# A change to a kernel

A Trainium2 kernel in raw Bass. Each change is traced through the code before it is run; then its result is given, and at the end why.

## The reference

~~~python
import numpy as np
import jax
import jax.numpy as jnp
def _softmax(x, axis=-1):
    return jax.nn.softmax(x, axis=axis)
def _gelu(x):
    return jax.nn.gelu(x, approximate=True)
def _silu(x):
    return jax.nn.silu(x)
def _sigmoid(x):
    return jax.nn.sigmoid(x)
def _layernorm(x, axis=-1, eps=1e-05):
    m = jnp.mean(x, axis=axis, keepdims=True)
    v = jnp.var(x, axis=axis, keepdims=True)
    return (x - m) / jnp.sqrt(v + eps)
def _scatter_add(tgt, idx, src, axis=0):
    return tgt.at[idx].add(src)
def _segment_sum(src, seg, n):
    return jax.ops.segment_sum(src, seg, n)
kernel_name = 'mk_prb_d1_jaxref_r4_d58d8e'
def setup_inputs(seed: int=0):
    np.random.seed(seed)
    _w = jnp.asarray
    def _L0_attn_setup():
        import jax, jax.numpy as jnp
        import numpy as np
        D_MODEL = 256
        N_HEADS = 16
        D_HEAD = D_MODEL // N_HEADS
        SEQ = 1024
        BATCH = 1
        key = jax.random.key(seed)
        kx, kq, kk, kv, ko = jax.random.split(key, 5)
        scale = (1.0 / D_MODEL) ** 0.5
        return {'x': jax.random.normal(kx, (BATCH, SEQ, D_MODEL), dtype=jnp.float32), 'W_Q': jax.random.normal(kq, (D_MODEL, D_MODEL), dtype=jnp.float32) * scale, 'W_K': jax.random.normal(kk, (D_MODEL, D_MODEL), dtype=jnp.float32) * scale, 'W_V': jax.random.normal(kv, (D_MODEL, D_MODEL), dtype=jnp.float32) * scale, 'W_o': jax.random.normal(ko, (D_MODEL, D_MODEL), dtype=jnp.float32) * scale}
    _L0_attn_in = _L0_attn_setup()
    def _L0_ffn_setup():
        import jax, jax.numpy as jnp
        import numpy as np
        E = 16
        F_C = 2.0
        D = 256
        I = 4 * D
        IS = 2 * D
        B, S = (4, 256)
        key = jax.random.key(seed)
        ks = jax.random.split(key, 8)
        w = 0.02
        return {'hidden_states': jax.random.normal(ks[0], (B, S, D), dtype=jnp.float32), 'gate_w': jax.random.normal(ks[1], (E, D), dtype=jnp.float32) * w, 'Wg': jax.random.normal(ks[2], (E, I, D), dtype=jnp.float32) * w, 'Wu': jax.random.normal(ks[3], (E, I, D), dtype=jnp.float32) * w, 'Wd': jax.random.normal(ks[4], (E, D, I), dtype=jnp.float32) * w, 'Sg': jax.random.normal(ks[5], (IS, D), dtype=jnp.float32) * w, 'Su': jax.random.normal(ks[6], (IS, D), dtype=jnp.float32) * w, 'Sd': jax.random.normal(ks[7], (D, IS), dtype=jnp.float32) * w}
    _L0_ffn_in = _L0_ffn_setup()
    _d = {'L0_attn_x': _L0_attn_in['x'], 'L0_attn_W_Q': _L0_attn_in['W_Q'], 'L0_attn_W_K': _L0_attn_in['W_K'], 'L0_attn_W_V': _L0_attn_in['W_V'], 'L0_attn_W_o': _L0_attn_in['W_o'], 'L0_ffn_gate_w': _L0_ffn_in['gate_w'], 'L0_ffn_Wg': _L0_ffn_in['Wg'], 'L0_ffn_Wu': _L0_ffn_in['Wu'], 'L0_ffn_Wd': _L0_ffn_in['Wd'], 'L0_ffn_Sg': _L0_ffn_in['Sg'], 'L0_ffn_Su': _L0_ffn_in['Su'], 'L0_ffn_Sd': _L0_ffn_in['Sd']}
    _x0 = _d['L0_attn_x']
    _d['L0_attn_x'] = jax.random.normal(jax.random.fold_in(jax.random.key(seed), 1), (1, 4096, 256), dtype=_x0.dtype)
    del _x0
    return _d
def reference(L0_attn_x, L0_attn_W_Q, L0_attn_W_K, L0_attn_W_V, L0_attn_W_o, L0_ffn_gate_w, L0_ffn_Wg, L0_ffn_Wu, L0_ffn_Wd, L0_ffn_Sg, L0_ffn_Su, L0_ffn_Sd):
    def _L0_attn_ref(x, W_Q, W_K, W_V, W_o):
        import jax, jax.numpy as jnp
        import numpy as np
        D_MODEL = 256
        N_HEADS = 16
        D_HEAD = D_MODEL // N_HEADS
        SEQ = 1024
        BATCH = 1
        B, S, _ = x.shape
        def heads(w):
            return (x @ w).reshape(B, S, N_HEADS, D_HEAD).transpose(0, 2, 1, 3)
        Q, K, V = (heads(W_Q), heads(W_K), heads(W_V))
        scores = jnp.einsum('bhqd,bhkd->bhqk', Q, K) / D_HEAD ** 0.5
        causal = jnp.triu(jnp.full((S, S), -jnp.inf, dtype=scores.dtype), k=1)
        scores = scores + causal
        probs = jax.nn.softmax(scores, axis=-1)
        out = jnp.einsum('bhqk,bhkd->bhqd', probs, V)
        out = out.transpose(0, 2, 1, 3).reshape(B, S, D_MODEL)
        return out @ W_o
    def _L0_ffn_ref(hidden_states, gate_w, Wg, Wu, Wd, Sg, Su, Sd):
        import jax, jax.numpy as jnp
        import numpy as np
        E = 16
        F_C = 2.0
        D = 256
        I = 4 * D
        IS = 2 * D
        B, S = (4, 256)
        b, s, d = hidden_states.shape
        T = b * s
        C = int(T * F_C / E)
        flat_x = hidden_states.reshape(T, d)
        logits = flat_x @ gate_w.T
        scores = jax.nn.softmax(logits, axis=-1).T
        topk_weight, topk_idx = jax.lax.top_k(scores, C)
        xg = flat_x[topk_idx]
        g = jnp.einsum('ecd,eid->eci', xg, Wg)
        u = jnp.einsum('ecd,eid->eci', xg, Wu)
        h = jax.nn.gelu(g, approximate=False) * u
        eo = jnp.einsum('eci,edi->ecd', h, Wd)
        eo = eo * topk_weight[..., None]
        flat_out = jnp.zeros_like(flat_x).at[topk_idx.reshape(-1)].add(eo.reshape(-1, d))
        out = flat_out.reshape(b, s, d)
        sg = hidden_states @ Sg.T
        su = hidden_states @ Su.T
        shared = jax.nn.gelu(sg, approximate=False) * su @ Sd.T
        return out + shared
    x = L0_attn_x
    xn = _layernorm(x, axis=-1)
    x = x + _L0_attn_ref(xn, L0_attn_W_Q, L0_attn_W_K, L0_attn_W_V, L0_attn_W_o) + _L0_ffn_ref(xn, L0_ffn_gate_w, L0_ffn_Wg, L0_ffn_Wu, L0_ffn_Wd, L0_ffn_Sg, L0_ffn_Su, L0_ffn_Sd)
    return x
_drawn_inputs = setup_inputs
def setup_inputs(seed=0):
    import zlib
    import numpy as np
    out = dict(_drawn_inputs(seed))
    spreads = {}
    factors = {'L0_ffn_gate_w': 8.0,
     'L0_ffn_Wg': 8.0,
     'L0_ffn_Wu': 8.0,
     'L0_ffn_Wd': 8.0,
     'L0_attn_W_Q': 8.0,
     'L0_attn_W_K': 8.0,
     'L0_attn_W_V': 8.0,
     'L0_attn_W_o': 8.0,
     'L0_ffn_Sg': 8.0,
     'L0_ffn_Su': 8.0,
     'L0_ffn_Sd': 8.0}
    for name, (base, spread) in spreads.items():
        noise = np.random.default_rng([zlib.crc32(name.encode()), seed]).standard_normal(out[name].shape)
        drawn = base * np.exp(spread * noise) if base else spread * noise
        out[name] = jnp.asarray(drawn.astype(out[name].dtype))
    for name, factor in factors.items():
        out[name] = (out[name] * factor).astype(out[name].dtype)
    return out
~~~

## The kernel

This version passes the check below. Parts that the changes do not touch are left out, as marked.

~~~python
import concourse.bass as bass
from concourse import mybir
from contextlib import ExitStack
F32 = mybir.dt.float32
F32R = mybir.dt.float32r
BF16 = mybir.dt.bfloat16
I32 = mybir.dt.int32
U32 = mybir.dt.uint32
ACT = mybir.ActivationFunctionType
ALU = mybir.AluOpType
AX = mybir.AxisListType
P = 128
T = 4096
D = 256
DC = D // P
H = 16
DH = D // H
# ... lines 18 to 22 left out
GT = 512
NG = T // GT
TG = GT // P
VW = 32
HG = 4
NHG = H // HG
TERMS = [(0, 0), (0, 1), (1, 0)]
KR = len(TERMS) * DH
KM = KR + 2
HALF = P // 2
# ... lines 33 to 38 left out
    def sb(self, name, shape, dt=F32):
        return self.ctx.enter_context(self.nc.sbuf_tensor(name, shape, dt))
    def bank(self, name, dt=F32, n=1):
        return self.ctx.enter_context(self.nc.psum_tensor(name, [P, 512 * n], dt))
    def sem(self, name):
        return self.ctx.enter_context(self.nc.semaphore(name))
class Chain:
    def __init__(self, eng, sem, per=0, i=0):
        self.eng, self.sem, self.n, self.first = eng, sem, 0, (i * per if per else 0)
# ... lines 48 to 52 left out
    def done(self):
# ... lines 54 to 57 left out
def constants(nc, k):
    k.identf = k.sb("identf", [P, P])
    k.half = [k.sb(f"half{n}", [P, P], BF16) for n in range(2)]
    k.before = k.sb("before", [P, P], BF16)
    k.onesf = k.sb("onesf", [P, P])
    k.onesb = k.sb("onesb", [P, P], BF16)
    k.maskqk = [k.sb(f"maskqk{n}", [P, P], BF16) for n in range(2)]
    k.maskkq = [k.sb(f"maskkq{n}", [P, P], BF16) for n in range(2)]
    s = k.sem("s_const")
    with nc.Block() as block:
        @block.gpsimd
        def _(eng):
# ... lines 70 to 77 left out
            ]:
                eng.affine_select(out=buf[:, :], in_=buf[:, :], pattern=[[st, P]], compare_op=op, fill=fill,
                                  base=base, channel_multiplier=ch).then_inc(s, 1)
            for i in range(2):
                rows = slice(i * HALF, (i + 1) * HALF)
                eng.wait_ge(s, len(fills) + 2 + 6 * i)
                for n in range(2):
# ... lines 85 to 88 left out
                    ]:
                        eng.affine_select(out=buf[rows, :], in_=buf[rows, :], pattern=[[st, P]], compare_op=op,
                                          fill=fill, base=ch * n * HALF, channel_multiplier=ch).then_inc(s, 1)
def project(nc, k, x, wq, wk, wv, gate, shared):
    ctx = ExitStack()
    c = Core(nc, ctx)
    with ctx:
        X = [c.sb(f"p_x{s}", [P, TG, D]) for s in range(2)]
# ... lines 97 to 119 left out
        s_hi, s_lo = (c.sem(f"p_{n}") for n in ("hi", "lo"))
# ... lines 121 to 126 left out
        with nc.Block() as block:
            @block.sync
            def _(eng):
                for s in range(2):
                    eng.dma_start(X[s][:, :, :], xg[s]).then_inc(s_x[s], 16)
# ... lines 132 to 135 left out
                def load(g, s):
                    wait_alone(k, eng, s_xn, g - 1)
                    eng.dma_start(X[s][:, :, :], xg[g]).then_inc(s_x[s], 16)
# ... lines 139 to 174 left out
            def _(eng):
# ... lines 176 to 180 left out
                base = ch.n
                NORM = TG + 1 + 5
                def norm(i, s):
# ... lines 184 to 194 left out
                    eng.tensor_scalar(VE[:, :], MV[:, :, 1], EPS, None, ALU.add).then_inc(s_ve, 1)
# ... lines 196 to 221 left out
                def rest(i, s):
# ... lines 223 to 247 left out
            def _(eng):
# ... lines 249 to 254 left out
                def rows(i, s):
                    g = 2 * i + s
                    eng.wait_ge(s_tr, g + 1)
                    eng.wait_ge(s_xst[s], 16 * i + 16)
                    for d in range(DC):
                        eng.copy(XS[s][:, d, :], pT[d][:, :]).then_inc(s_xs, 1)
# ... lines 261 to 280 left out
            def _(eng):
# ... lines 282 to 316 left out
class Scores:
    def __init__(self, k):
# ... lines 319 to 334 left out
        self.s_d, self.s_lg, self.s_exp, self.s_dq, self.s_st, self.s_io = (
            k.sem(f"r_{n}") for n in ("d", "lg", "exp", "dq", "sst", "io"))
    def gpsimd(self, eng):
        k = self.k
        eng.iota(k.IOTA[:, :], [[1, 32]], base=0, channel_multiplier=0, allow_small_or_imprecise_dtypes=True)
        eng.iota(k.PCOL[:, :], [[1, 1]], base=0, channel_multiplier=1, allow_small_or_imprecise_dtypes=True)
        eng.iota(k.TROW[:, :], [[P, NT]], base=0, channel_multiplier=0, allow_small_or_imprecise_dtypes=True)
# ... lines 342 to 345 left out
    def scalar(self, eng):
        eng.wait_ge(self.s_lg, 1)
        eng.activation(self.k.SC[:, :, :], self.k.SC[:, :, :], ACT.Exp).then_inc(self.s_exp, 1)
    def sync(self, eng):
        eng.wait_ge(self.s_st, 1)
        eng.dma_start(self.k.table.rearrange("(t p) w -> p t w", p=P)[:, :, D:TW],
                      self.ST[:, :, :]).then_inc(self.s_dq, 16)
    def vector(self, eng):
# ... lines 354 to 357 left out
        ch(eng.tensor_reduce(MX[:, :], by_t, AX.X, ALU.max))
        eng.tensor_tensor(SC[:, :, :], SC[:, :, :], wide, ALU.subtract).then_inc(self.s_lg, 1)
        eng.wait_ge(self.s_exp, 1)
        ch(eng.tensor_reduce(MX[:, :], by_t, AX.X, ALU.add))
        ch(eng.reciprocal(MX[:, :], MX[:, :]))
        ch(eng.tensor_tensor(SC[:, :, :], SC[:, :, :], wide, ALU.mult))
        eng.tensor_copy(ST[:, :, :], by_t).then_inc(self.s_st, 1)
# ... lines 365 to 367 left out
def count(eng, k, step):
    step(eng.tensor_tensor(k.CAND[:, :], k.TH[:, :], k.BIT[:, :], ALU.bitwise_or))
    step(eng.tensor_tensor(k.GE[:, :, :], k.SC[:, :, :],
                           k.CAND[:, :, None].bitcast(F32).to_broadcast([P, E, NT]), ALU.is_ge))
    eng.tensor_reduce(k.CN[:, :], k.GE[:, :, :], AX.X, ALU.add).then_inc(k.s_cn, 1)
# ... lines 373 to 388 left out
class Lists:
# ... lines 390 to 410 left out
    def slots_dve(self, eng, banks):
# ... lines 412 to 417 left out
        for S, tot in ((self.SA, banks[0]), (self.SE, banks[2])):
            ch(eng.tensor_tensor_scan(flat(S), flat(k.RUN), tot[:, :], 0.0, ALU.mult, ALU.add))
        ch(eng.tensor_copy(self.N[:, :], self.SA[:, :, NT - 1]))
        for S, tot, loc in ((self.SA, *banks[0:2]), (self.SE, *banks[2:4])):
            ch(eng.tensor_tensor(flat(S), flat(S), tot[:, :], ALU.subtract))
            ch(eng.tensor_tensor(flat(S), flat(S), loc[:, :], ALU.add))
        ch(eng.tensor_tensor(self.SE[:, :, :], self.SE[:, :, :],
                             self.N[:, :, None].to_broadcast([P, E, NT]), ALU.add))
        for S, M in ((self.SA, self.ABV), (self.SE, self.EQU)):
            ch(eng.scalar_tensor_tensor(flat(S), flat(S), -float(T), flat(M), ALU.add, ALU.mult))
        ch(eng.scalar_tensor_tensor(flat(self.SLI), flat(self.SA), float(T), flat(self.SE), ALU.add, ALU.add))
# ... lines 429 to 434 left out
    def slots_pe(self, eng, banks, acc):
        k, flat = self.k, lambda b: b[:, :, :].rearrange("p e t -> p (e t)")
        for n, (ps, w, m) in enumerate(zip(banks, (k.onesb, k.before) * 2, (self.ABV,) * 2 + (self.EQU,) * 2)):
# ... lines 438 to 460 left out
    def finish_pe(self, eng, acc, out):
# ... lines 462 to 466 left out
        for f in range(4):
            for a in range(2):
                col = 32 * f + 16 * a
                last = eng.matmul(out[0:16, f * P:(f + 1) * P], k.identf[:, col:col + 16],
# ... lines 471 to 480 left out
        eng.wait_ge(self.s_ids, 1)
        eng.dma_start(self.k.idx.rearrange("e (h l) -> h e l", l=32),
                      self.IDU[:, :].rearrange("h (e l) -> h e l", l=32)).then_inc(self.s_dq, 16)
        eng.wait_ge(self.s_dq, 16)
def attend(nc, k, shared):
    ctx = ExitStack()
    c = Core(nc, ctx)
# ... lines 488 to 494 stand in the diff
    START = [sum(BLOCKS[:t]) for t in range(len(TILES) + 1)]
    ALL = START[-1]
    BLOCK = [(t, b) for t in range(len(TILES)) for b in range(BLOCKS[t])]
    with ctx:
# ... lines 499 to 508 stand in the diff
        pM = [c.bank(f"a_pm{n}") for n in range(BANKS)]
        pS = [c.bank(f"a_ps{n}") for n in range(HEADS)]
        pO = c.bank("a_po")
        s_kv = [[c.sem(f"a_kv{p}{n}") for n in range(NQ)] for p in range(2)]
# ... lines 513 to 543 stand in the diff
            for t in range(LAST + 1):
# ... lines 545 to 594 stand in the diff
        KV = 16 * (2 * len(TERMS) + 1)
        QS = 16 * 2 * len(TERMS)
        MS = 16 * 2 * 2
        with nc.Block() as block:
            @block.sync
            def _(eng):
                def fetch_q(t):
                    g, j = TILES[t]
                    for n, (tq, _) in enumerate(TERMS):
                        for i in range(2):
                            row = i * HALF + n * DH
                            eng.dma_start(QT[t % SLOTS][row:row + DH, :, :].bitcast(F32),
                                          qv[0, tq, i, :, 2 * g:2 * g + 2, j * GT:(j + 1) * GT]
                                          ).then_inc(s_q[t % SLOTS], 16)
                def fetch_kv(g, n):
                    for m, (_, tk) in enumerate(TERMS):
                        for i in range(2):
                            row = i * HALF + m * DH
                            eng.dma_start(KT[g % 2][row:row + DH, :, n * GT:(n + 1) * GT].bitcast(F32),
                                          qv[1, tk, i, :, 2 * g:2 * g + 2, n * GT:(n + 1) * GT]
                                          ).then_inc(s_kv[g % 2][n], 16)
                    eng.dma_start(V[g % 2][:, n * NB:(n + 1) * NB, :],
                                  vv[:, n * NB:(n + 1) * NB, g * HG * VW:(g + 1) * HG * VW]
                                  ).then_inc(s_kv[g % 2][n], 16)
                def store_rows(t):
                    g, j = TILES[t]
                    eng.wait_ge(s_mf, BANKS + AT["out", t] + 1)
                    eng.dma_start(av[:, j * NB:(j + 1) * NB, g * HG * DH:(g + 1) * HG * DH],
                                  AN[t % 2][:, :, :]).then_inc(s_as[t % 2], 16)
                def store_max(t):
                    eng.wait_ge(s_mf, BANKS + AT["max", t] + 1)
                    for n in range(2):
# ... lines 627 to 633 stand in the diff
                        fetch_q(n)
                    eng.wait_ge(s_one, 2 * n + 2)
                    fetch_kv(0, n)
                for t in range(LAST + 1):
                    if ("max", t) not in IN:
                        store_max(t)
                for n, w in enumerate(shared):
                    eng.dma_start(k.WSH[n][:, :, 1, :].bitcast(F32),
                                  w.rearrange("(c p) n -> p c n", p=P)).then_inc(s_ws, 16)
# ... lines 643 to 659 stand in the diff
                store_rows(LAST)
                for t in range(2):
                    eng.wait_ge(s_as[t], 16 * (LAST + 1) // 2)
                for t in range(LAST + 1 - SLOTS, LAST + 1):
                    eng.wait_ge(s_q[t % SLOTS], QS * (t // SLOTS + 1))
                    eng.wait_ge(s_nq[t % SLOTS], MS * (t // SLOTS + 1))
                for p in range(2):
                    for n in range(NQ):
                        eng.wait_ge(s_kv[p][n], KV * NHG // 2)
            @block.gpsimd
            def _(eng):
                for p in range(2):
                    for n in range(NQ):
                        for i in range(2):
                            eng.memset(KT[p][i * HALF + 2 * DH:i * HALF + KM, :, n * GT:(n + 1) * GT].bitcast(F32),
                                       1.0).then_inc(s_one, 1)
                            eng.wait_ge(s_one, 2 * (p * NQ + n) + i + 1)
                soft.gpsimd(eng)
                eng.wait_ge(s_ws, 16 * len(shared))
                for n in range(len(shared)):
                    eng.tensor_copy(k.WSH[n][:, :, 0, :], k.WSH[n][:, :, 1, :].bitcast(F32)).then_inc(s_wh, 1)
                    eng.wait_ge(s_wh, n + 1)
# ... lines 682 to 699 stand in the diff
                                      ALU.subtract).then_inc(s_mf, 1)
                def bit(n, ps):
                    eng.tensor_scalar(k.MK[:, :], ps[:, 0:E], CAP - 0.5, None, ALU.is_ge).then_inc(s_mf, 1)
                    eng.wait_ge(s_mf, BANKS + AT["bit", n] + 1)
                    step = Chain(eng, k.s_bis, 4, n)
                    step(eng.copy_predicated(k.TH[:, :], k.MK[:, :], k.CAND[:, :]))
                    count(eng, k, step)
                    step.done()
                def rows(t, ps):
                    v = ps[:, :].rearrange("p (b h w) -> p b h w", b=NB, w=VW)
                    if t > 1:
                        eng.wait_ge(s_as[t % 2], 16 * (t // 2))
                    eng.reciprocal(RD[t % 2][:, :, :], v[:, :, :, DH]).then_inc(s_rd, 1)
                    eng.wait_ge(s_rd, t + 1)
                    eng.tensor_tensor(AN[t % 2][:, :, :].rearrange("p b (h d) -> p b h d", h=HG), v[:, :, :, 0:DH],
                                      RD[t % 2][:, :, :, None].to_broadcast([P, NB, HG, DH]),
                                      ALU.mult).then_inc(s_mf, 1)
                for n, u in enumerate(USES):
                    ps = pM[n % BANKS]
                    eng.wait_ge(s_mb, n + 1)
                    if u[0] == "unit":
                        unit(u, ps)
                    elif u[0] == "max":
                        maxima(u[1], ps)
                    elif u[0] == "bit":
                        bit(u[1], ps)
                    else:
# ... lines 727 to 765 stand in the diff
                    return eng.transpose(ps[0:HG * NB, 0:P], NM[t % 2][:, :], k.identf[:, :])
                def bit(n, ps):
                    eng.wait_ge(k.s_cn, n + 1)
                    return eng.matmul(ps[:, 0:E], k.onesf[:, :], k.CN[:, :], start=True, stop=True)
                def rows(t, ps):
                    eng.wait_ge(s_ev, t + 1)
                    for r in range(NB):
                        last = eng.transpose(ps[:, r * P:(r + 1) * P], OT[t % 2][:, r * P:(r + 1) * P], k.identf[:, :])
                    return last
                def use(u):
                    n = AT[u]
                    ps = pM[n % BANKS]
                    if n >= BANKS:
                        eng.wait_ge(s_mf, n + 1)
                    if u[0] == "unit":
                        last = unit(u, ps)
                    elif u[0] == "max":
                        last = maxima(u[1], ps)
                    elif u[0] == "bit":
                        last = bit(u[1], ps)
# ... lines 786 to 836 stand in the diff
def low(eng, parts, whole):
    return eng.tensor_tensor(parts[1], whole, parts[0].bitcast(F32), ALU.subtract)
def mix(nc, k, x, wo, sg, su, sd, out):
    ctx = ExitStack()
    c = Core(nc, ctx)
    IC = IS // P
    WG, WU, WD, WO = range(4)
    with ctx:
        W = k.WSH
        XP = [c.sb(f"m_xp{s}", [P, DC, 2, GT], F32R) for s in range(2)]
        X = [c.sb(f"m_x{s}", [P, TG, D]) for s in range(2)]
        XT = [c.sb(f"m_xt{s}", [P, DC, GT]) for s in range(2)]
        A = [c.sb(f"m_a{s}", [P, TG, D]) for s in range(2)]
        AT = c.sb("m_at", [P, DC, 2, GT], F32R)
        O = [c.sb(f"m_o{s}", [P, TG, D]) for s in range(2)]
        G = [c.sb(f"m_g{n}", [P, GT]) for n in range(2)]
        HF = [c.sb(f"m_hf{n}", [P, GT]) for n in range(2)]
        HP = [c.sb(f"m_hp{n}", [P, 2, GT], F32R) for n in range(4)]
# ... lines 855 to 858 left out
        pO = [c.bank(f"m_po{n}") for n in range(2)]
        lists = Lists(c, k)
        sums = [pG[1], pU[1], *pO]
# ... lines 862 to 870 left out
        with nc.Block() as block:
            @block.sync
            def _(eng):
                def fetch(g, s):
                    eng.dma_start(XT[s][:, :, :].rearrange("p d n -> p (d n)"), k.xt[g]).then_inc(s_xin[s], 16)
                    eng.dma_start(A[s][:, :, :], ag[g]).then_inc(s_in[s], 16)
                    eng.dma_start(X[s][:, :, :], xg[g]).then_inc(s_in[s], 16)
# ... lines 878 to 889 left out
                lists.finish_sync(eng)
# ... lines 891 to 895 left out
            def _(eng):
# ... lines 897 to 910 left out
            def _(eng):
                with eng.Fori(0, NG // 2) as i:
                    for s in range(2):
                        g = 2 * i + s
                        for ic in range(IC):
                            m = IC * g + ic
                            if ic < DC:
                                eng.wait_ge(s_t, DC * g + ic + 1)
                                eng.copy(AT[:, ic, HIGH, :], pT[:, :]).then_inc(s_ah, 1)
# ... lines 920 to 923 left out
                            eng.copy(HP[ic % 4][:, HIGH, :], HF[ic % 2][:, :]).then_inc(s_hh, 1)
            @block.vector
            def _(eng):
                def group(i, s):
                    g = 2 * i + s
                    for ic in range(IC):
                        m = IC * g + ic
                        if ic < DC:
                            eng.wait_ge(s_ah, DC * g + ic + 1)
                            low(eng, (AT[:, ic, HIGH, :], AT[:, ic, LOW, :]), pT[:, :]).then_inc(s_al, 1)
# ... lines 934 to 939 left out
                        lists.rows_dve(eng, m, ic % 2)
# ... lines 941 to 943 left out
                    for t in range(TG):
                        eng.tensor_tensor(O[s][:, t, :], X[s][:, t, :],
                                          pO[t // 2][:, (t % 2) * D:(t % 2 + 1) * D],
                                          ALU.add).then_inc(s_oe, 1)
                lists.slots_dve(eng, sums)
# ... lines 949 to 951 left out
                lists.finish_dve(eng, pI, pT)
            @block.tensor
            def _(eng):
                def product(ps, lhs, rhs, terms, first=True, last=True):
                    n = [(d, a, b) for d in terms for a, b in PAIRS]
                    for q, (d, a, b) in enumerate(n):
                        ins = eng.matmul(ps, lhs(d, a), rhs(d, b), start=first and q == 0,
                                         stop=last and q == len(n) - 1, skip_group_check=True)
                    return ins
                def up(g, s, ic):
                    eng.wait_ge(s_h, IC * g + ic + 1)
                    for w, ps in ((WG, pG), (WU, pU)):
                        last = product(ps[ic % 2][:, :], lambda d, a: W[w][:, d, a, ic * P:(ic + 1) * P],
                                       lambda d, b: XP[s][:, d, b, :], range(DC))
                    last.then_inc(s_gu, 1)
                def rows(lhs, rhs, terms, first, last):
                    for t in range(TG):
                        ins = product(pO[t // 2][:, (t % 2) * D:(t % 2 + 1) * D],
                                      lambda d, a: lhs(d, a)[:, t * P:(t + 1) * P], rhs, terms,
                                      first and t % 2 == 0, last)
                    return ins
# ... lines 973 to 976 left out
                lists.slots_pe(eng, sums, pI)
                def group(i, s):
                    g = 2 * i + s
                    eng.wait_ge(s_in[s], 32 * i + 32)
                    for d in range(DC):
# ... lines 982 to 988 left out
                        if d == 1:
                            eng.wait_ge(lists.s_slot, 1)
# ... lines 991 to 993 left out
                    rows(lambda d, a: AT[:, d, a, :], lambda d, b: W[WO][:, d, b, :], range(DC), True, False)
# ... lines 995 to 1005 left out
def experts(nc, k, wg, wu, wd, out):
# ... lines 1007 to 1010 left out
    with ctx:
# ... lines 1012 to 1026 left out
        pO = [c.bank(f"e_po{n}") for n in range(2)]
        s_w = [c.sem(f"e_sw{s}") for s in range(2)]
        s_iy = [c.sem(f"e_siy{s}") for s in range(2)]
        s_t, s_xh, s_xl, s_w4, s_sc, s_add = (c.sem(f"e_{n}") for n in ("t", "sxh", "sxl", "w4", "sc", "add"))
# ... lines 1031 to 1034 left out
        rows = out.rearrange("a t d -> (a t) d")
# ... lines 1036 to 1044 left out
        with nc.Block() as block:
            @block.sync
            def _(eng):
# ... lines 1048 to 1069 left out
            def _(eng):
                with eng.Fori(0, E // 2) as i:
                    for s in range(2):
# ... lines 1073 to 1078 left out
                        for t in range(TG):
                            eng.indirect_dma_start(out=rows, out_offset=bass.IndirectOffsetOnAxis(
                                ap=IY[s][:, t:t + 1], axis=0), in_=Y[s][t][:, :], in_offset=None,
                                compute_op=ALU.add).then_inc(s_sc, 16)
# ... lines 1083 to 1087 left out
            def _(eng):
                def high_gate_up(i, s, ic):
# ... lines 1090 to 1093 left out
                    eng.copy(WGUP[:, ic, HIGH, :, :], gate_up(s, ic)).then_inc(s_guh, 1)
                def high_down(i, s, ic):
                    eng.copy(WDP[:, ic, HIGH, :], WD[s][:, ic, :]).then_inc(s_dh, 1)
                def tokens(e, s, d):
                    if d == 0:
                        eng.wait_ge(s_t, e + 1)
                    eng.copy(XT[s][:, d, HIGH, :], pT[d][:, :]).then_inc(s_xh, 1)
# ... lines 1101 to 1105 left out
                with eng.Fori(0, E // 2) as i:
                    for s in range(2):
                        e = 2 * i + s
                        for ic in range(IC):
# ... lines 1110 to 1115 left out
                            eng.copy(HP[ic % 4][:, HIGH, :], HF[ic % 2][:, :]).then_inc(s_hh, 1)
# ... lines 1117 to 1121 left out
            def _(eng):
# ... lines 1123 to 1167 left out
            def _(eng):
# ... lines 1169 to 1266 left out
~~~

## The check

Each version is built for the chip and then run in the instruction-level simulator with its race detector on. The run must end, and the outputs must be finite and agree with the reference within bounds. A version can fail by a data race, a semaphore race, a deadlock, NaN or inf, wrong values, a read of memory that it has not written, or a refusal by the build. The simulator fills memory that was never written with NaN and refuses most reads of bytes that still belong to an earlier tile.

## Change 1, to the kernel above

~~~diff
--- before.py
+++ after.py
@@ -488,7 +488,7 @@
     NQ = T // GT
     NB = TG
     NKB = T // P
-    BANKS, HEADS, SLOTS = 4, 3, 8
+    BANKS, HEADS, SLOTS, PBUF = 4, 3, 7, 3
     TILES = [(g, j) for g in range(NHG) for j in (range(NQ) if g % 2 == 0 else range(NQ - 1, -1, -1))]
     LAST = len(TILES) - 1
     BLOCKS = [NB * (j + 1) for _, j in TILES]
@@ -499,10 +499,10 @@
         KT = [c.sb(f"a_k{n}", [HALF + KM, 2, T], F32R) for n in range(2)]
         QT = [c.sb(f"a_q{n}", [HALF + KM, 2, GT], F32R) for n in range(SLOTS)]
         V = [c.sb(f"a_v{n}", [P, NKB, HG * VW]) for n in range(2)]
-        PR = [c.sb(f"a_p{n}", [P, HG, GT]) for n in range(2)]
+        PR = [c.sb(f"a_p{n}", [P, HG, GT]) for n in range(PBUF)]
         MP = [c.sb(f"a_mp{n}", [P, HG * NB, NQ]) for n in range(2)]
         NM = [c.sb(f"a_nm{n}", [P, HG * NB]) for n in range(2)]
-        NMX = [c.sb(f"a_nb{n}", [HG * NB, 2, P], F32R) for n in range(SLOTS)]
+        NMX = [c.sb(f"a_nb{n}", [HG * NB, 2, P], F32R) for n in range(2)]
         OT = [c.sb(f"a_ot{n}", [P, GT]) for n in range(2)]
         RD = [c.sb(f"a_rd{n}", [P, NB, HG]) for n in range(2)]
         AN = [c.sb(f"a_an{n}", [P, NB, HG * DH]) for n in range(2)]
@@ -513,31 +513,79 @@
         s_q = [c.sem(f"a_sq{n}") for n in range(SLOTS)]
         s_nq = [c.sem(f"a_nq{n}") for n in range(SLOTS)]
         s_one, s_mb, s_mf, s_nm, s_sp = (c.sem(f"a_{n}") for n in ("one", "mb", "mf", "snm", "sp"))
-        s_st, s_ex, s_pv, s_ev, s_rd = (c.sem(f"a_{n}") for n in ("st", "ex", "pv", "ev", "srd"))
+        s_st, s_ex, s_sel, s_pv, s_ev, s_rd = (c.sem(f"a_{n}") for n in ("st", "ex", "sel", "pv", "ev", "srd"))
         s_as = [c.sem(f"a_as{n}") for n in range(2)]
         s_ws, s_wh, s_wl = (c.sem(f"a_{n}") for n in ("sws", "wh", "wl"))
         soft = k.soft
-        SPAN = 4
+        SPAN = 5
         BITS = 32
-        UNITS = [[("unit", t, a, r, kc, i) for kc in range(j + 1) for a in range(2) for r in range(NB) for i in range(2)]
-                 for t, (_, j) in enumerate(TILES)]
-        def columns(u):
-            _, t, a, r, kc, i = u
+        CHUNK = 3 * P
+        def columns(t, r, kc):
             return GT if kc < TILES[t][1] else (r + 1) * P
+        def units(t):
+            out = []
+            for kc in range(TILES[t][1] + 1):
+                for r in range(NB):
+                    both = 2 * columns(t, r, kc) <= GT
+                    out += [("unit", t, heads, r, kc, i) for heads in ([(0, 1)] if both else [(0,), (1,)]) for i in range(2)]
+            return out
+        UNITS = [units(t) for t in range(LAST + 1)]
         def skipped(blk):
             t, b = BLOCK[blk]
             return max(0, b - NB * TILES[t][1]) * P
+        def diagonal(blk):
+            t, b = BLOCK[blk]
+            return b >= NB * TILES[t][1]
         def cost(u):
-            return columns(u) + 62 if u[0] == "unit" else {"max": 700, "out": 900, "bit": 2000}[u[0]]
+            if u[0] == "unit":
+                return len(u[2]) * columns(u[1], u[3], u[4]) + 62
+            return {"max": 700, "out": 900, "bit": 2000}[u[0]]
+        def windows():
+            todo = []
+            for blk in range(ALL):
+                both = 2 * (GT - skipped(blk)) <= GT
+                todo.append([("score", blk, heads, i) for heads in ([(0, 1)] if both else [(0,), (1,)]) for i in range(2)])
+            out, issued, blk, pv, col = [], {}, 0, 0, skipped(0)
+            while pv < ALL:
+                items, pieces, room = [], [], CHUNK
+                while blk < ALL and len(items) < HEADS and (blk < pv + PBUF):
+                    items.append((blk, len(todo[blk]) - 1))
+                    todo[blk].pop()
+                    if not todo[blk]:
+                        issued[blk] = len(out)
+                        blk += 1
+                short = blk < ALL and len(items) < HEADS
+                while pv < ALL and pv in issued and (room > 0 or short):
+                    if issued[pv] + 1 + diagonal(pv) > len(out) and not short and blk < ALL:
+                        break
+                    end = min(GT, col + max(room, P) // P * P)
+                    pieces.append((pv, col, end))
+                    room -= end - col
+                    col = end
+                    if col == GT:
+                        tile = BLOCK[pv][0]
+                        pv += 1
+                        short = False
+                        if pv < ALL:
+                            col = skipped(pv)
+                            if BLOCK[pv][0] != tile:
+                                break
+                out.append((items, pieces))
+            return out
+        WINDOWS = windows()
+        BEGIN = {BLOCK[blk][0]: n for n, (items, _) in reversed(list(enumerate(WINDOWS))) for blk, _ in items}
+        OVER = {BLOCK[blk][0]: n for n, (_, pieces) in enumerate(WINDOWS) for blk, _, end in pieces}
         def plan():
-            others = [[] for _ in range(ALL)]
+            n = len(WINDOWS)
+            others = [[] for _ in range(n)]
             for t in range(LAST):
-                others[START[t + 1] + 2].append(("out", t))
-            for n in range(BITS):
-                others[START[-1] - 140 + 4 * n].append(("bit", n))
-            length = [400 + 3.4 * (GT - skipped(b)) for b in range(ALL)]
-            at = [sum(length[:b]) for b in range(ALL + 1)]
-            due = [START[t] - SPAN for t in range(LAST + 1)]
+                others[OVER[t] + 1].append(("out", t))
+            for b in range(BITS):
+                others[BEGIN[LAST] - 5 * (BITS - b)].append(("bit", b))
+            length = [100 + sum(60 + GT - skipped(blk) for blk, _ in items) / 2 + sum(2 * (y - x) for _, x, y in pieces)
+                      for items, pieces in WINDOWS]
+            at = [sum(length[:w]) for w in range(n + 1)]
+            due = [BEGIN[t] - SPAN for t in range(LAST + 1)]
             first = [u for t in range(LAST + 1) if due[t] <= 0 for u in UNITS[t] + [("max", t)]]
             rest = [u for t in range(LAST + 1) if due[t] > 0 for u in UNITS[t] + [("max", t)]]
             goals = []
@@ -545,50 +593,57 @@
                 if due[t] > 0:
                     done = sum(cost(u) for u in rest if u[1] <= t) + sum(cost(u) for ls in others[:due[t]] for u in ls)
                     goals.append((at[due[t]], done))
-            lists, done = [], 0
-            for b in range(ALL):
-                rate = max([(y - done) / (x - at[b]) for x, y in goals if x > at[b]], default=0)
-                room = rate * length[b] - sum(cost(u) for u in others[b])
-                done += sum(cost(u) for u in others[b])
+            lists, done, owed = [], 0, 0
+            for w in range(n):
+                rate = max([(y - done) / (x - at[w]) for x, y in goals if x > at[w]], default=0)
+                room = rate * length[w] - sum(cost(u) for u in others[w])
+                done += sum(cost(u) for u in others[w])
                 lists.append([])
                 while rest and room >= cost(rest[0]) / 2:
                     t = rest[0][1]
-                    if t >= SLOTS and b < START[t - SLOTS + 1] + 4:
+                    if t >= SLOTS and w < BEGIN[t - SLOTS + 1] + 5:
                         break
                     room -= cost(rest[0])
                     done += cost(rest[0])
-                    lists[b].append(rest.pop(0))
-                lists[b] += others[b]
-                lists[b].sort(key=lambda u: u[0] != "unit")
-                for u in lists[b]:
-                    assert u[0] != "max" or b < due[u[1]], (u, b)
+                    lists[w].append(rest.pop(0))
+                lists[w] += others[w]
+                for u in lists[w]:
+                    assert u[0] != "max" or w < due[u[1]], (u, w)
             assert not rest
             return first, lists
         FIRST, LISTS = plan()
-        TAIL = [("out", LAST)]
-        USES = FIRST + [u for ls in LISTS for u in ls] + TAIL
-        AT = {u: n for n, u in enumerate(USES)}
-        IN = {u: b for b, ls in enumerate(LISTS) for u in ls}
         def stream():
             out, tile = [], 0
-            for blk in range(ALL):
-                heads = [(a, i) for a in range(2) for i in range(2)]
-                units = [u for u in LISTS[blk] if u[0] == "unit"]
-                row = []
-                while heads or units:
-                    if heads:
-                        want = 1 - units[0][5] if units else 1 - tile
-                        h = next((h for h in heads if h[1] == want), heads[0])
-                        heads.remove(h)
-                        row.append(("score", *h))
-                        tile = h[1]
-                    if units:
-                        row.append(units.pop(0))
-                        tile = row[-1][5]
+            left = {blk: [(heads, i) for heads in ([(0, 1)] if 2 * (GT - skipped(blk)) <= GT else [(0,), (1,)])
+                          for i in range(2)] for blk in range(ALL)}
+            for (items, pieces), ls in zip(WINDOWS, LISTS):
+                us, row = [u for u in ls if u[0] == "unit"], []
+                for blk, _ in items:
+                    want = 1 - us[0][5] if us else 1 - tile
+                    h = next((h for h in left[blk] if h[1] == want), left[blk][0])
+                    left[blk].remove(h)
+                    row.append(("score", blk, *h))
+                    tile = h[1]
+                    if us:
+                        u = next((u for u in us if u[5] != tile), us[0])
+                        us.remove(u)
+                        row.append(u)
+                        tile = u[5]
+                row += us
+                row += [("piece", *piece) for piece in pieces]
+                row += [u for u in ls if u[0] != "unit"]
                 out.append(row)
             return out
         STREAM = stream()
-        ORDER = [[u[1:] for u in row if u[0] == "score"] for row in STREAM]
+        TAIL = [("out", LAST)]
+        USES = FIRST + [u for row in STREAM for u in row if u[0] not in ("score", "piece")] + TAIL
+        AT = {u: n for n, u in enumerate(USES)}
+        IN = {u: w for w, row in enumerate(STREAM) for u in row}
+        SCORES = [u for row in STREAM for u in row if u[0] == "score"]
+        NTH = {u: n for n, u in enumerate(SCORES)}
+        SCORED = [max(n for u, n in NTH.items() if u[1] == blk) + 1 for blk in range(ALL)]
+        DIAG = [sum(diagonal(q) for q in range(blk + 1)) for blk in range(ALL)]
+        FINAL = {t: max(n for n, u in enumerate(USES) if u[0] == "unit" and u[1] == t) for t in range(LAST + 1)}
         qv = k.qkd.rearrange("w t (a i d) n -> w t i d a n", i=2, d=DH)
         vv = k.vd.rearrange("(b p) w -> p b w", p=P)
         av = k.attn.rearrange("(b p) w -> p b w", p=P)
@@ -627,7 +682,7 @@
                         for i in range(2):
                             row = i * HALF + KR + n
                             eng.dma_start(QT[t % SLOTS][row:row + 1, :, :].bitcast(F32).rearrange("o a n -> o (a n)"),
-                                          NMX[t % SLOTS][i * 2 * NB:(i + 1) * 2 * NB, n, :].bitcast(F32)
+                                          NMX[t % 2][i * 2 * NB:(i + 1) * 2 * NB, n, :].bitcast(F32)
                                           ).then_inc(s_nq[t % SLOTS], 16)
                 for n in range(NQ):
                     if n < SLOTS:
@@ -643,17 +698,17 @@
                 eng.wait_ge(s_one, 4 * NQ)
                 for n in range(NQ):
                     fetch_kv(1, n)
-                for blk in range(ALL):
+                for w in range(len(WINDOWS)):
                     for t in range(LAST + 1):
-                        if SLOTS <= t and blk == START[t - SLOTS + 1]:
-                            eng.wait_ge(s_pv, blk)
+                        if SLOTS <= t and w == BEGIN[t - SLOTS + 1] + 1:
+                            eng.wait_ge(s_st, SCORED[START[t - SLOTS + 1] - 1])
                             fetch_q(t)
-                        if IN.get(("max", t)) == blk - 1:
+                        if IN.get(("max", t)) == w - 1:
                             store_max(t)
-                        if IN.get(("out", t)) == blk - 1:
+                        if IN.get(("out", t)) == w - 1:
                             store_rows(t)
                     for g in range(2, NHG):
-                        n = blk - START[(g - 1) * NQ] - 4
+                        n = w - OVER[(g - 1) * NQ - 1] - 5
                         if 0 <= n < NQ:
                             eng.wait_ge(s_pv, START[(g - 1) * NQ])
                             fetch_kv(g, n)
@@ -682,18 +737,28 @@
                     eng.tensor_tensor(k.WSH[n][:, :, 1, :], k.WSH[n][:, :, 1, :].bitcast(F32),
                                       k.WSH[n][:, :, 0, :].bitcast(F32), ALU.subtract).then_inc(s_wl, 1)
                     eng.wait_ge(s_wl, n + 1)
+                for blk in range(ALL):
+                    if diagonal(blk):
+                        off, pr = skipped(blk), PR[blk % PBUF]
+                        eng.wait_ge(s_ex, SCORED[blk])
+                        eng.affine_select(out=pr[:, :, off:off + P], in_=pr[:, :, off:off + P], pattern=[[0, HG], [1, P]],
+                                          compare_op=ALU.is_ge, fill=0.0, base=0, channel_multiplier=-1).then_inc(s_sel, 1)
             @block.vector
             def _(eng):
                 def unit(u, ps):
-                    _, t, a, r, kc, i = u
-                    row = (i * 2 + a) * NB + r
-                    eng.tensor_reduce(MP[t % 2][:, row, kc:kc + 1], ps[:, 0:columns(u)], AX.X, ALU.max).then_inc(s_mf, 1)
-                    if u == UNITS[t][-1]:
+                    _, t, heads, r, kc, i = u
+                    w, mp = columns(t, r, kc), MP[t % 2][:, :, :].rearrange("p (i a r) n -> p i a r n", i=2, r=NB)
+                    eng.tensor_reduce(mp[:, i, heads[0]:heads[-1] + 1, r, kc],
+                                      ps[:, 0:len(heads) * w].rearrange("p (a n) -> p a n", n=w),
+                                      AX.X, ALU.max).then_inc(s_mf, 1)
+                    if AT[u] == FINAL[t]:
                         eng.wait_ge(s_mf, BANKS + AT[u] + 1)
-                        eng.tensor_reduce(NM[t % 2][:, :], MP[t % 2][:, :, 0:kc + 1], AX.X, ALU.max,
+                        eng.tensor_reduce(NM[t % 2][:, :], MP[t % 2][:, :, 0:TILES[t][1] + 1], AX.X, ALU.max,
                                           negate=True).then_inc(s_nm, 1)
                 def maxima(t, ps):
-                    nb = NMX[t % SLOTS]
+                    nb = NMX[t % 2]
+                    if t > 1:
+                        eng.wait_ge(s_nq[(t - 2) % SLOTS], MS * ((t - 2) // SLOTS + 1))
                     eng.tensor_copy(nb[:, 0, :], ps[0:HG * NB, 0:P]).then_inc(s_sp, 1)
                     eng.wait_ge(s_sp, t + 1)
                     eng.tensor_tensor(nb[:, 1, :], ps[0:HG * NB, 0:P], nb[:, 0, :].bitcast(F32),
@@ -727,39 +792,49 @@
                         rows(u[1], ps)
             @block.scalar
             def _(eng):
-                for blk, (t, b) in enumerate(BLOCK):
-                    off = skipped(blk)
-                    if blk > 1:
-                        eng.wait_ge(s_pv, blk - 1)
-                    for n, (a, i) in enumerate(ORDER[blk], HG * blk):
-                        eng.wait_ge(s_st, n + 1)
-                        eng.activation(PR[blk % 2][:, 2 * a + i, off:GT], pS[n % HEADS][:, off:GT],
-                                       ACT.Exp).then_inc(s_ex, 1)
-                    if b == 0 and t:
-                        eng.wait_ge(s_pv, blk)
-                        eng.copy(OT[(t - 1) % 2][:, :], pO[:, :]).then_inc(s_ev, 1)
-                eng.wait_ge(s_pv, ALL)
-                eng.copy(OT[LAST % 2][:, :], pO[:, :]).then_inc(s_ev, 1)
+                def exps(u):
+                    _, blk, heads, i = u
+                    n, off = NTH[u], skipped(blk)
+                    w = GT - off
+                    if blk >= PBUF:
+                        eng.wait_ge(s_pv, blk - PBUF + 1)
+                    eng.wait_ge(s_st, n + 1)
+                    pr = PR[blk % PBUF][:, :, :].rearrange("p (a i) n -> p i a n", i=2)
+                    eng.activation(pr[:, i, heads[0]:heads[-1] + 1, off:GT],
+                                   pS[n % HEADS][:, 0:len(heads) * w].rearrange("p (a n) -> p a n", n=w),
+                                   ACT.Exp).then_inc(s_ex, 1)
+                def rows(t):
+                    eng.wait_ge(s_pv, START[t + 1])
+                    eng.copy(OT[t % 2][:, :], pO[:, :]).then_inc(s_ev, 1)
+                for w, row in enumerate(STREAM):
+                    for u in row:
+                        if u[0] == "score":
+                            exps(u)
+                    for t in range(LAST + 1):
+                        if OVER[t] == w:
+                            rows(t)
             @block.tensor
             def _(eng):
                 def unit(u, ps):
-                    _, t, a, r, kc, i = u
+                    _, t, heads, r, kc, i = u
                     g, j = TILES[t]
-                    if u == UNITS[t][0]:
-                        eng.wait_ge(s_q[t % SLOTS], QS * (t // SLOTS + 1))
-                    if u == UNITS[t][0] or (u == UNITS[t][16 * kc] and g < 2):
+                    if g < 2 and kc not in seen[t]:
                         eng.wait_ge(s_kv[g % 2][kc], KV * (g // 2 + 1))
-                    if u == UNITS[t][0] and g > 1 and t % NQ == 0:
+                    if g > 1 and t % NQ == 0 and not seen[t]:
                         for n in range(NQ):
                             eng.wait_ge(s_kv[g % 2][n], KV * (g // 2 + 1))
-                    w = columns(u)
+                    if not seen[t]:
+                        eng.wait_ge(s_q[t % SLOTS], QS * (t // SLOTS + 1))
+                    seen[t].add(kc)
+                    w = columns(t, r, kc)
                     tile, lo = slice(i * HALF, i * HALF + KR), slice(i * HALF, (i + 1) * HALF)
-                    last = eng.matmul(ps[:, 0:w], QT[t % SLOTS][tile, a, r * P:(r + 1) * P],
-                                      KT[g % 2][tile, a, kc * GT:kc * GT + w], start=True, stop=kc < j)
-                    if kc == j:
-                        for m in range(2):
-                            last = eng.matmul(ps[:, w - P:w], k.half[m][lo, :], k.maskqk[m][lo, :],
-                                              start=False, stop=m == 1)
+                    for n, a in enumerate(heads):
+                        last = eng.matmul(ps[:, n * w:(n + 1) * w], QT[t % SLOTS][tile, a, r * P:(r + 1) * P],
+                                          KT[g % 2][tile, a, kc * GT:kc * GT + w], start=True, stop=kc < j)
+                        if kc == j:
+                            for m in range(2):
+                                last = eng.matmul(ps[:, n * w + w - P:n * w + w], k.half[m][lo, :], k.maskqk[m][lo, :],
+                                                  start=False, stop=m == 1)
                     return last
                 def maxima(t, ps):
                     eng.wait_ge(s_nm, t + 1)
@@ -786,51 +861,45 @@
                     else:
                         last = rows(u[1], ps)
                     last.then_inc(s_mb, 1)
-                def score(blk, a, i):
+                def score(u):
+                    _, blk, heads, i = u
                     t, b = BLOCK[blk]
-                    g, j = TILES[t]
-                    n = HG * blk + ORDER[blk].index((a, i))
-                    ps, off = pS[n % HEADS], skipped(blk)
-                    tile, lo = slice(i * HALF, i * HALF + KM), slice(i * HALF, (i + 1) * HALF)
+                    n, off = NTH[u], skipped(blk)
+                    ps, tile, w = pS[n % HEADS], slice(i * HALF, i * HALF + KM), GT - off
+                    if b == 0 and u == next(s for s in SCORES if s[1] == blk):
+                        eng.wait_ge(s_nq[t % SLOTS], MS * (t // SLOTS + 1))
                     if n >= HEADS:
                         eng.wait_ge(s_ex, n - HEADS + 1)
-                    last = eng.matmul(ps[:, off:GT], KT[g % 2][tile, a, b * P:(b + 1) * P],
-                                      QT[t % SLOTS][tile, a, off:GT], start=True, stop=b < NB * j)
-                    if b >= NB * j:
-                        for m in range(2):
-                            last = eng.matmul(ps[:, off:off + P], k.half[m][lo, :], k.maskkq[m][lo, :],
-                                              start=False, stop=m == 1)
+                    for m, a in enumerate(heads):
+                        last = eng.matmul(ps[:, m * w:(m + 1) * w], KT[TILES[t][0] % 2][tile, a, b * P:(b + 1) * P],
+                                          QT[t % SLOTS][tile, a, off:GT], start=True, stop=True)
                     last.then_inc(s_st, 1)
-                def product(blk):
+                def piece(blk, lo, hi):
                     t, b = BLOCK[blk]
-                    g, j = TILES[t]
-                    off = skipped(blk)
-                    eng.wait_ge(s_ex, HG * blk + HG)
+                    eng.wait_ge(s_ex, SCORED[blk])
+                    if diagonal(blk):
+                        eng.wait_ge(s_sel, DIAG[blk])
                     if b == 0 and t:
                         eng.wait_ge(s_ev, t)
                     for h in range(HG):
-                        last = eng.matmul(pO[h * VW:(h + 1) * VW, off:GT], V[g % 2][:, b, h * VW:(h + 1) * VW],
-                                          PR[blk % 2][:, h, off:GT], start=b == 0, stop=b == BLOCKS[t] - 1,
+                        last = eng.matmul(pO[h * VW:(h + 1) * VW, lo:hi], V[TILES[t][0] % 2][:, b, h * VW:(h + 1) * VW],
+                                          PR[blk % PBUF][:, h, lo:hi], start=b == 0, stop=b == BLOCKS[t] - 1,
                                           skip_group_check=True)
-                    last.then_inc(s_pv, 1)
+                    if hi == GT:
+                        last.then_inc(s_pv, 1)
+                seen = [set() for _ in TILES]
                 eng.sem_inc(s_mf, BANKS)
                 for u in FIRST:
                     use(u)
                 eng.wait_ge(s_one, 2 * NQ)
-                for blk, (t, b) in enumerate(BLOCK):
-                    if b == 0:
-                        eng.wait_ge(s_nq[t % SLOTS], MS * (t // SLOTS + 1))
-                    for u in STREAM[blk]:
+                for row in STREAM:
+                    for u in row:
                         if u[0] == "score":
-                            score(blk, *u[1:])
+                            score(u)
+                        elif u[0] == "piece":
+                            piece(*u[1:])
                         else:
                             use(u)
-                    if blk:
-                        product(blk - 1)
-                    for u in LISTS[blk]:
-                        if u[0] != "unit":
-                            use(u)
-                product(ALL - 1)
                 use(("out", LAST))
 HIGH, LOW = 0, 1
 PAIRS = [(HIGH, HIGH), (HIGH, LOW), (LOW, HIGH)]
~~~

### Trace

1. The hunks, in order.
- Constants: `SLOTS` 8 to 7, new `PBUF = 3`; `PR` gets 3 buffers, `NMX` goes from 8 to 2.
- New `s_sel`; `SPAN` 5; `CHUNK = 384`. `units` and scores may pair two heads in one bank. `windows()` splits PV work into column pieces. `plan`/`stream` now count windows.
- sync: `NMX[t % 2]`, and `fetch_q` waits on `s_st` instead of `s_pv`.
- gpsimd: a new loop of `affine_select` on `PR` for diagonal blocks.
- vector: paired maxima, `FINAL`, and a new `s_nq` wait before `NMX` is rewritten.
- scalar: packed exps into `PR[blk % PBUF]`, `pS` read from column 0.
- tensor: `score` loses its two mask matmuls; `product` becomes `piece(blk, lo, hi)` on `pO`.

2. Space per partition. `PR` adds 4·512·4 = 8192 bytes. `QT` drops one buffer of 2·512·4 = 4096. `NMX` drops six of 2·128·4 = 1024, so 6144. The net is −2048 bytes, so SBUF does not grow. PSUM banks are unchanged.

3. `windows()` by hand, tile 0 (g = 0, j = 0, blocks 0..3, `skipped` 0, 128, 256, 384).
- The numbers of scores are 4, 4, 2, 2, because 2·512 and 2·384 exceed 512 while 2·256 and 2·128 do not.
- Window 0: three scores of block 0, no piece.
- Window 1: the last of block 0 (`issued[0] = 1`) and two of block 1. For pv 0, 1 + 1 + 1 = 3 > 1 and `short` is false, so it breaks.
- Window 2: two of block 1 and one of block 2. 3 > 2, so it breaks.
- Window 3: one of block 2; block 3 fails `blk < pv + PBUF` (3 < 3). One item, so `short` is true. The first piece ends at min(512, 0 + 384), giving (0, 0, 384) and room 0. `short` is still true, so the loop goes on: end = 384 + 128, giving (0, 384, 512). Then pv = 1 and `short` is false.
- Window 4: two of block 3, then `short`, and the piece (1, 128, 512).

4. Is `affine_select` geometrically right? The partition is key p, the column n is query `off + n`, and `pattern=[[0, HG], [1, P]]` with multiplier −1 keeps n − p ≥ 0. Block b starts at key j·512 + off, the same origin as the queries. Columns above off + 128 are wholly causal and columns below `off` are never read. The triangle is right. The operand is SBUF, legal for GpSimd.

5. Is the select ordered? It waits for `s_ex >= SCORED[blk]`, and `piece` waits for both `s_ex` and `eng.wait_ge(s_sel, DIAG[blk])`. The next writer of that `PR` buffer waits for `s_pv >= blk - PBUF + 1`, which follows the final piece of the old block. That piece followed the select. For block 3 the wait is `s_pv >= 1`, met by window 3's piece, which precedes block 3's scores in window 4. No cycle there.

6. What values does Exp now see? `unit` still adds `k.maskqk` before its maximum, so the subtracted maximum covers only allowed keys. `score` no longer adds `maskkq`, so Exp sees future keys against that smaller maximum. With W_Q and W_K multiplied by 8, their entries have deviation 0.5. Q and K elements have about 0.5·16 = 8, and a scaled 16-term score has about 64·4/4 = 64. For query 0 the maximum is its own score, while the largest of 127 future ones lies near +160. The exponent often exceeds 88.7, the fp32 limit. Exp in tile 0's first block therefore writes +inf into `PR`. The select replaces those elements with 0.0 before any matmul, so they do not reach `pO`. An inf does appear on the way.

7. `piece` on `pO`: `start=b == 0` is passed per piece. For block 0 there are two such pieces: columns 0:384 and 384:512 of the same bank, each head in its own 32-partition quadrant. The Trainium skill's PSUM page says a `first_mm` matmul clears the written bits of the whole 2 KiB bank in the quadrants it writes, leaving the data. It also says a later matmul without it overwrites where the bit is clear. After (0, 384, 512), columns 0:384 hold block 0's product with clear bits. Piece (1, 128, 512) has `start=False`: columns 128:384 are overwritten and 384:512 are added. Block 0's share for queries 128..383 is gone. `skip_group_check=True` turns off any group check at that call.

8. Does this recur? At each tile change the loop breaks, so a new tile's block 0 begins with room 384 in a fresh window and col 0. Its first end is 384, never 512, so each tile's block 0 is split. Later tiles lose 128 keys for columns 0:384.

9. What follows for query 128? In tile 0 its surviving denominator comes only from block 1, where it may see key 128 alone. The maximum subtracted is over 129 keys, near +165, while its own score has deviation 64. In most heads the gap passes 104 and the exponential underflows to 0 in fp32. The ones column in `V` (column `DH`) then gives denominator 0. `eng.reciprocal(RD...)` gives inf, and the numerator 0 multiplied by inf gives NaN in `AN`. That goes to `k.attn` and on to the output. Heads and rows are many, so at least one such case is all but certain. Scalar Exp's exact underflow is not needed in detail, because gaps well above 104 are common.

10. `NMX[t % 2]`: `maxima` waits `s_nq[(t - 2) % SLOTS] >= MS*((t-2)//SLOTS + 1)`. For t = 2 that is slot 0 at 64, four DMAs of 16, the full count of tile 0's stores. It is closed by that line.

11. `QT` reuse: `fetch_q(7)` waits for `s_st` to reach the last score of tile 0. Matmuls complete in program order, and tile 0's units came earlier. `store_max(7)` is issued later on the same queue after its own `s_mf` wait, and it writes other rows. Planning forbids a unit of tile t before `BEGIN[t - SLOTS + 1] + 5`.

12. Paired units: head 0's product and its two mask matmuls finish before head 1's `start=True` in the same bank. That start clears bits only, and head 0 receives nothing afterwards, so its data stay. Widths 2·w ≤ 512 fit the bank. The packed scores have `start=True, stop=True` and no accumulation, so they are safe too. The reduce writes `mp[:, i, heads, r, kc]` with row (2i + a)·4 + r, as before.

13. Reordered units: `FINAL[t]` is the largest use index among tile t's units, and the NM reduction follows that wait. The `seen` sets wait for the K chunk or Q on first use in whatever order. Both close.

14. Ranking. The unmasked Exp overflows at the very first block (step 6), which is an inf on the way. Independently, block 0's split start drops its contribution (step 7), and the zero denominators of step 9 become inf and NaN in the output. Both come from the data and fixed program order, on every schedule. Plain wrong values are the fallback if no denominator vanished, which the score spread makes improbable. The forecast is a non-finite value.

Verdict before the run: it produces NaN or inf (chance of passing: 3 in 100).

### Result

The version produced NaN or inf.

~~~text
NonfiniteError: dt.float32@a_ps0_set:[[512, 128], [1, 512]]_acted has 43 nonfinite elements, 0.06561279296875%
~~~

## Trying a fix

Step 6 found it: `a_ps0` is `pS[0]`, and 43 of the 128 × 512 exponentials (0.0656 percent) are non-finite, before the select can zero them. The mask must precede `ACT.Exp`, so `maskkq` returns. Step 7's repeated `start` on `pO` is mended too.

~~~diff
--- before.py
+++ after.py
@@ -867,4 +867,5 @@
                     n, off = NTH[u], skipped(blk)
                     ps, tile, w = pS[n % HEADS], slice(i * HALF, i * HALF + KM), GT - off
+                    lo = slice(i * HALF, (i + 1) * HALF)
                     if b == 0 and u == next(s for s in SCORES if s[1] == blk):
                         eng.wait_ge(s_nq[t % SLOTS], MS * (t // SLOTS + 1))
@@ -873,5 +874,9 @@
                     for m, a in enumerate(heads):
                         last = eng.matmul(ps[:, m * w:(m + 1) * w], KT[TILES[t][0] % 2][tile, a, b * P:(b + 1) * P],
-                                          QT[t % SLOTS][tile, a, off:GT], start=True, stop=True)
+                                          QT[t % SLOTS][tile, a, off:GT], start=True, stop=not diagonal(blk))
+                        if diagonal(blk):
+                            for q in range(2):
+                                last = eng.matmul(ps[:, m * w:m * w + P], k.half[q][lo, :], k.maskkq[q][lo, :],
+                                                  start=False, stop=q == 1)
                     last.then_inc(s_st, 1)
                 def piece(blk, lo, hi):
@@ -884,5 +889,5 @@
                     for h in range(HG):
                         last = eng.matmul(pO[h * VW:(h + 1) * VW, lo:hi], V[TILES[t][0] % 2][:, b, h * VW:(h + 1) * VW],
-                                          PR[blk % PBUF][:, h, lo:hi], start=b == 0, stop=b == BLOCKS[t] - 1,
+                                          PR[blk % PBUF][:, h, lo:hi], start=b == 0 and lo == 0, stop=b == BLOCKS[t] - 1,
                                           skip_group_check=True)
                     if hi == GT:
~~~

Future keys are masked before Exp, at `m * w` in the packed bank, and each head closes before the next one's start. Block 0's second piece finds clear bits and overwrites columns 384:512, leaving the bits of 0:384 set. No buffer or semaphore count changes. The select now rewrites values that should already be zero. The remaining risk is a scheduling or race fault in the windows that the early stop hid. Chance of passing: 83 in 100.

The patched version passed the check.

The run confirms the three hunks together and tests neither the mask nor the `start` hunk alone, and the patched version was not run on a chip. The patch cures both faults. It gives up masking by the select alone: diagonal blocks take the two mask matmuls per head again, while the `affine_select` and the `s_sel` wait stay as more work and order than needed.

## Why change 1 failed

A mask applied after Exp cannot bound what Exp receives, so the subtracted value must keep every element that Exp reads below the overflow limit. `unit` takes its maximum over masked scores. Before the change, `score` added `maskkq` under the same limits, and that kept the two sides in agreement.

The second rule is the written-bit rule of the Trainium skill's PSUM page. The old `product` issued block 0 as one matmul per head over the whole width, so its `start=b == 0` came once per bank and quadrant in each tile. With pieces, only the one at `lo == 0` may carry it.

The code suggests that only the checker objects to the inf: `fill=0.0` replaces exactly those elements before `piece` reads them, under `s_sel`. How a chip's Exp overflows was not run. The chip would still be wrong through the repeated start; no run shows that fault alone.

The trace in hindsight. The forecast was right, and step 6 decided it, naming the unmasked Exp and its first block. Step 8 is false in part. It says "Later tiles lose 128 keys for columns 0:384"; in a later tile with j = 0, block 1 starts at column 128, so only columns 128:384 lose them. The window trips of step 3 and the 2048 bytes of step 2 recount correctly. Step 6 took the 1/4 scaling of Q·K from the reference, since that part of the projection is left out. Step 9 (zero denominators, NaN in `AN`) relies on the left-out filling of `V` and was never reached.

To carry over. When a causal mask moves from before an Exp to after it, check whether the subtracted maximum still covers the elements that are now unmasked, because they can overflow even if a later select discards them. When an accumulating product is split by columns, check that only the first matmul of each accumulation in the bank and quadrant carries the start flag.
